# A change to a kernel

A Trainium2 kernel in Tile for eight cores. Each change is traced through the code before it is run; then its result is given, and at the end why.

## The inputs

From the reference program:

~~~python
kernel_name = 'mk_adaln_d1_jaxref_r8_efa4a6'
~~~

The reference program's inputs, by name, type and shape, before any split over the cores:

~~~text
L0_attn_x: bfloat16 [2, 1024, 256]
L0_attn_g_norm: bfloat16 [256]
L0_attn_Wq: bfloat16 [256, 2048]
L0_attn_Wkv: bfloat16 [256, 256]
L0_attn_Wout: bfloat16 [2048, 256]
L0_attn_g_out: bfloat16 [256]
L0_ffn_router_w: bfloat16 [8, 256]
L0_ffn_w1: bfloat16 [8, 352, 256]
L0_ffn_w2: bfloat16 [8, 256, 176]
L0_c: bfloat16 [2, 256]
L0_wmod: bfloat16 [256, 1536]
~~~

## The kernel

This version passes the check below.

~~~python
import concourse.tile as tile
import concourse.bass as bass
from concourse import mybir
from concourse.masks import make_identity
BF = mybir.dt.bfloat16
F16 = mybir.dt.float16
F32 = mybir.dt.float32
U32 = mybir.dt.uint32
AF = mybir.ActivationFunctionType
OP = mybir.AluOpType
AX = mybir.AxisListType
ET = mybir.EngineType
_ALL = ("core_a", "core_b", "hbm")
GROUPS = [list(range(8))]
def input_shard_spec():
    return {
        "L0_attn_x": (None, _ALL, None),
        "L0_ffn_w1": (_ALL, None, None),
        "L0_ffn_w2": (_ALL, None, None),
    }
def kernel(tc, ins, outs):
    nc = tc.nc
    from contextlib import ExitStack
    with ExitStack() as ctx:
        sb = ctx.enter_context(tc.sbuf_pool(name="sb", bufs=1))
        wk = ctx.enter_context(tc.sbuf_pool(name="wk", bufs=2))
        dram = ctx.enter_context(tc.tile_pool(name="dram", bufs=1, space=bass.MemoryType.DRAM))
        psS = ctx.enter_context(tc.psum_pool(name="psS", bufs=3))
        psO = ctx.enter_context(tc.psum_pool(name="psO", bufs=2))
        psM = ctx.enter_context(tc.psum_pool(name="psM", bufs=3))
        modd = dram.tile([4, 2, 256], F32, name="modd")
        every = [sb.tile([128, 8, 258], F16, name=f"every{b}") for b in range(2)]
        W1 = sb.tile([128, 4, 1408], BF, name="W1")
        W2d = dram.tile([8, 2, 88, 256], BF, name="W2d")
        fall = [sb.tile([128, 8, 258], BF, name="fall0")]
        fpart = [sb.tile([32, 8, 256], BF, name=f"fpart{i}") for i in range(4)]
        fslow = [sb.tile([128, 8, 256], BF, name=f"fslow{b}") for b in range(2)]
        cc = ctx.enter_context(tc.collective(
            replica_groups=GROUPS, sems=11,
            shared_outs=[every[0][:], every[1][:], W1[:], W2d[:], fall[0][:], *(t[:] for t in fpart), fslow[0][:], fslow[1][:]]))
        _body(tc, nc, ins, outs[0], sb, wk, psS, psO, psM, every, W1, W2d, modd, fall, fpart, fslow, cc)
def _body(tc, nc, ins, out, sb, wk, psS, psO, psM, every, W1, W2d, modd, fall, fpart, fslow, cc):
    from contextlib import ExitStack
    order = ExitStack()
    order.enter_context(tc.manual_schedule(engines={ET.PE, ET.Activation, ET.DVE, ET.Pool, ET.SP}))
    x_d, wmod_d, c_d = ins["L0_attn_x"], ins["L0_wmod"], ins["L0_c"]
    V, S, G, PE = nc.vector, nc.scalar, nc.gpsimd, nc.tensor
    def pm(shape, dt=F32, name="pm"):
        return psM.tile(shape, dt, tag="pm", name=name)
    def pS(shape, dt=F32, name="s"):
        return psS.tile(shape, dt, tag="s", name=name)
    def pO(shape, dt=F32, name="o"):
        return psO.tile(shape, dt, tag="o", name=name)
    x = sb.tile([128, 2, 256], BF, name="x")
    nc.sync.dma_start(out=x[:], in_=x_d.rearrange("b p c -> p b c"))
    cT = sb.tile([128, 2, 2], BF, name="cT")
    nc.scalar.dma_start(out=cT[:], in_=c_d.rearrange("b (k p) -> p b k", p=128))
    wm0 = sb.tile([128, 2, 512], BF, name="wm0")
    wmr = wmod_d.rearrange("(k p) n -> p k n", p=128)
    for cols in (slice(256, 512), slice(0, 256)):
        nc.sync.dma_start(out=wm0[:, :, cols], in_=wmr[:, :, cols])
    gn = sb.tile([128, 2], BF, name="gn")
    nc.sync.dma_start(out=gn[:], in_=ins["L0_attn_g_norm"].rearrange("(k p) -> p k", p=128))
    wkv = sb.tile([128, 2, 256], BF, name="wkv")
    nc.sync.dma_start(out=wkv[:], in_=ins["L0_attn_Wkv"].rearrange("(k p) n -> p k n", p=128))
    wq = sb.tile([128, 2, 2048], BF, name="wq")
    wqr = ins["L0_attn_Wq"].rearrange("(k p) n -> p k n", p=128)
    for i in range(2):
        nc.sync.dma_start(out=wq[:, :, 1024 * i:1024 * i + 1024], in_=wqr[:, :, 1024 * i:1024 * i + 1024])
    w1o = sb.tile([88, 4, 256], BF, name="w1o")
    nc.sync.dma_start(out=w1o[:], in_=ins["L0_ffn_w1"][0].rearrange("(t p) c -> p t c", p=88))
    w2o = sb.tile([128, 2, 176], BF, name="w2o")
    nc.sync.dma_start(out=w2o[:], in_=ins["L0_ffn_w2"][0].rearrange("(t p) c -> p t c", p=128))
    rw8 = sb.tile([8, 256], BF, name="rw8")
    nc.sync.dma_start(out=rw8[:], in_=ins["L0_ffn_router_w"][:, :])
    go = sb.tile([128, 2], BF, name="go")
    nc.sync.dma_start(out=go[:], in_=ins["L0_attn_g_out"].rearrange("(k p) -> p k", p=128))
    dz = sb.tile([128, 512], BF, name="dz")
    V.memset(dz[:], 0.0)
    mhalf = sb.tile([128, 4], F32, name="mhalf")
    V.memset(mhalf[:], -0.5)
    send = [sb.tile([128, 258], F16, name=f"send{b}") for b in range(2)]
    for b in range(2):
        V.memset(send[b][:, 256:258], 1.0)
    warm = sb.tile([128, 1], F32, name="warm")
    S.activation(out=warm[:], in_=dz[:, 0:1], func=AF.Tanh)
    idb = sb.tile([128, 128], BF, name="idb")
    make_identity(nc, idb[:])
    idh = sb.tile([128, 128], F16, name="idh")
    V.tensor_copy(idh[:], idb[:])
    iota8 = sb.tile([128, 8], F32, name="iota8")
    G.iota(iota8[:], [[1, 8]], base=0, channel_multiplier=0, allow_small_or_imprecise_dtypes=True)
    ones = sb.tile([128, 1], BF, name="ones")
    V.memset(ones[:], 1.0)
    dps = pS([128, 512], name="dummy")
    def dummies(n, w=512):
        for _ in range(n):
            PE.matmul(dps[:, 0:w], dz[:, 0:128], dz[:, 0:w], start=True, stop=True)
    dummies(6)
    def stats(src, name):
        st = sb.tile([128, 6], F32, name="st_" + name)
        V.bn_stats(st[:], src)
        mv = sb.tile([128, 2], F32, name="mv_" + name)
        V.bn_aggr(mv[:], st[:])
        return mv
    def rsq(out_ap, src, eps):
        n = src.shape[-1]
        e = wk.tile([128, n], F32, name="rsq_e", bufs=6)
        V.tensor_scalar(e[:], src, eps, None, OP.add)
        G.tensor_tensor(out_ap, e[:], mhalf[:, 0:n], OP.pow)
    r1 = [sb.tile([128, 1], F32, name=f"r1_{b}") for b in range(2)]
    xc = [sb.tile([128, 256], F32, name=f"xc{b}") for b in range(2)]
    st0 = sb.tile([128, 6], F32, name="st_h1_0")
    V.bn_stats(st0[:], x[:, 0, :])
    th = sb.tile([128, 2, 2], F32, name="th")
    S.activation(out=th[:], in_=cT[:], func=AF.Tanh, scale=0.5)
    chc = sb.tile([128, 2, 2], F32, name="chc")
    V.tensor_scalar(chc[:], cT[:], 0.5, None, OP.mult)
    mv0 = sb.tile([128, 2], F32, name="mv_h1_0")
    V.bn_aggr(mv0[:], st0[:])
    sc = sb.tile([128, 2, 2], F16, name="sc")
    V.scalar_tensor_tensor(sc[:], th[:], 1.0, chc[:], OP.add, OP.mult)
    rsq(r1[0][:], mv0[:, 1:2], 1e-5)
    V.tensor_scalar(xc[0][:], x[:, 0, :], mv0[:, 0:1], None, OP.subtract)
    def mod_mm(dst, b, w, col):
        for k in range(2):
            PE.matmul(dst, sc[:, b, k:k + 1].to_broadcast([128, 128]), w[:, k, col:col + dst.shape[-1]],
                      start=(k == 0), stop=(k == 1))
    CA = [None, None]
    SA = [None, None]
    for b in range(2):
        al = pO if b == 0 else pS
        CA[b] = al([128, 256], name=f"ca{b}")
        mod_mm(CA[b][:], b, wm0, 256)
        SA[b] = al([128, 256], name=f"sa{b}")
        mod_mm(SA[b][:], b, wm0, 0)
    dummies(6, 256)
    xnT = [[sb.tile([128, 128], F16, name=f"xnT{b}{k}") for k in range(2)] for b in range(2)]
    epsk = [sb.tile([128, 1], F32, name=f"epsk{b}") for b in range(2)]
    epsq = [sb.tile([128, 1], F32, name=f"epsq{b}") for b in range(2)]
    r2 = [sb.tile([128, 1], F32, name=f"r2_{b}") for b in range(2)]
    z = [sb.tile([128, 256], F32, name=f"z{b}") for b in range(2)]
    hh = [sb.tile([128, 256], F32, name=f"h{b}") for b in range(2)]
    hs = [sb.tile([128, 1], F32, name=f"hs{b}") for b in range(2)]
    xn = [sb.tile([128, 256], F16, name=f"xn{b}") for b in range(2)]
    def z_op(b):
        V.scalar_tensor_tensor(z[b][:], CA[b][:], 1.0, xc[b][:], OP.add, OP.mult)
    def h_op(b):
        V.scalar_tensor_tensor(hh[b][:], z[b][:], r1[b][:], SA[b][:], OP.mult, OP.add, accum_out=hs[b][:])
    def hs_op(b):
        V.tensor_scalar(hs[b][:], hs[b][:], 1.0 / 256, None, OP.mult)
    def xn_op(b):
        V.tensor_scalar(xn[b][:], hh[b][:], hs[b][:], None, OP.subtract)
    gnf = sb.tile([128, 2], F32, name="gnf")
    def xnT_op(b):
        tp = [pm([128, 128], F16, name=f"xnT_ps{k}") for k in range(2)]
        for k in range(2):
            PE.transpose(tp[k][:], xn[b][:, k * 128:(k + 1) * 128], idh[:])
        S.activation(out=xnT[b][0][:], in_=tp[0][:], func=AF.Copy, scale=gnf[:, 0:1])
        V.tensor_scalar(xnT[b][1][:], tp[1][:], gnf[:, 1:2], None, OP.mult)
    def h_stats(b):
        h_stats2(b, stats(hh[b][:], f"h2_{b}"))
    def h_stats2(b, mv):
        rsq(r2[b][:], mv[:, 1:2], 1e-5)
        V.tensor_scalar(epsk[b][:], mv[:, 1:2], 1e-5, 6.25e-14, OP.add, OP.mult)
        V.tensor_scalar(epsq[b][:], mv[:, 1:2], 1e-5, 2.0 ** -12 * 1e-12, OP.add, OP.mult)
    KV = [None, None]
    RK = [sb.tile([128, 1], F32, name=f"rk{b}") for b in range(2)]
    ssk = [sb.tile([128, 1], F32, name=f"ssk{b}") for b in range(2)]
    kn = [sb.tile([128, 128], F16, name=f"kn{b}") for b in range(2)]
    def kv_mm(b):
        KV[b] = pm([128, 256], name="kv_ps")
        for k in range(2):
            PE.matmul(KV[b][:], xnT[b][k][:], wkv[:, k, :], start=(k == 0), stop=(k == 1))
        sqk = sb.tile([128, 128], F32, name=f"sqk{b}")
        S.activation(out=sqk[:], in_=KV[b][:, 0:128], func=AF.Square, scale=0.25, accum_out=ssk[b][:])
    def v_op(b):
        V.tensor_scalar(send[b][:, 128:256], KV[b][:, 128:256], r2[b][:], None, OP.mult)
    ok = sb.tile([128, 48], F32, name="ok")
    def k_check(b):
        V.scalar_tensor_tensor(send[b][:, 257:258], ssk[b][:], RK[b][:], RK[b][:], OP.mult, OP.mult)
    def q_check(b, j, ss, r):
        c = ok[:, 16 * b + 4 * j:16 * b + 4 * j + 4]
        G.tensor_tensor(c, ss, r, OP.mult)
        G.tensor_tensor(c, c, r, OP.mult)
    def kn_op(b):
        V.tensor_scalar(kn[b][:], KV[b][:, 0:128], RK[b][:], None, OP.mult)
    def kT_op(b):
        kt = pm([128, 128], F16, name="kT_ps")
        PE.transpose(kt[:], kn[b][:], idh[:])
        V.tensor_copy(send[b][:, 0:128], kt[:])
    def head_send(b):
        cc.remote_dma_broadcast_einops(every[b][:], send[b][:], remote_sem=cc.sems[b], repeat="R p f -> S p R f")
        cc.wait_inc(cc.sems[b], 16, acquire=[every[b][:]])
    qT = [[sb.tile([128, 4, 128], F16, name=f"qT{b}{j}") for j in range(4)] for b in range(2)]
    def q_mm(b, j, alloc):
        qp = alloc([128, 4, 128], name="q_ps")
        for k in range(2):
            PE.matmul(qp[:], xnT[b][k][:], wq[:, k, j * 512:(j + 1) * 512], start=(k == 0), stop=(k == 1))
        return qp
    def q_rest(b, j, qp):
        sq = wk.tile([128, 4, 128], F32, name="sq")
        S.activation(out=sq[:], in_=qp[:], func=AF.Square, scale=0.25)
        yield
        yield
        ss = wk.tile([128, 4], F32, name="ss", bufs=4)
        V.tensor_reduce(ss[:], sq[:], axis=AX.X, op=OP.add)
        yield
        r = wk.tile([128, 4], F32, name="rq", bufs=4)
        rsq(r[:], ss[:], epsq[b][:])
        yield
        yield
        yield
        yield
        qn = wk.tile([128, 4, 128], F16, name="qn", bufs=3)
        V.tensor_tensor(qn[:], qp[:], r[:].unsqueeze(2).to_broadcast([128, 4, 128]), OP.mult)
        yield
        yield
        tp = pm([128, 4, 128], F16, name="qT_ps")
        for h in range(4):
            PE.transpose(tp[:, h, :], qn[:, h, :], idh[:])
        yield
        V.tensor_copy(qT[b][j][:], tp[:])
        q_check(b, j, ss[:], r[:])
        yield
    def q_chunk(b, j):
        qp = q_mm(b, j, pm)
        yield
        yield from q_rest(b, j, qp)
    def run(g, n=99):
        for _ in range(n):
            if next(g, 0) == 0:
                return
    st1 = sb.tile([128, 6], F32, name="st_h1_1")
    V.bn_stats(st1[:], x[:, 1, :])
    z_op(0)
    mv1 = sb.tile([128, 2], F32, name="mv_h1_1")
    V.bn_aggr(mv1[:], st1[:])
    h_op(0)
    rsq(r1[1][:], mv1[:, 1:2], 1e-5)
    V.tensor_copy(gnf[:], gn[:])
    hs_op(0)
    V.tensor_scalar(xc[1][:], x[:, 1, :], mv1[:, 0:1], None, OP.subtract)
    xn_op(0)
    sth = sb.tile([128, 6], F32, name="st_h2_0")
    V.bn_stats(sth[:], hh[0][:])
    xnT_op(0)
    mvh = sb.tile([128, 2], F32, name="mv_h2_0")
    V.bn_aggr(mvh[:], sth[:])
    z_op(1)
    h_stats2(0, mvh)
    kv_mm(0)
    q0 = q_mm(0, 0, pO)
    ss = sb.tile([128, 4], F32, name="ss0")
    sq = sb.tile([128, 4, 128], F32, name="sq0")
    rq = sb.tile([128, 4], F32, name="rq0")
    qn = sb.tile([128, 4, 128], F16, name="qn0")
    for h in range(4):
        S.activation(out=sq[:, h, :], in_=q0[:, h, :], func=AF.Square, scale=0.25, accum_out=ss[:, h:h + 1])
    rsq(RK[0][:], ssk[0][:], epsk[0][:])
    v_op(0)
    rsq(rq[:, 0:2], ss[:, 0:2], epsq[0][:])
    kn_op(0)
    k_check(0)
    rsq(rq[:, 2:4], ss[:, 2:4], epsq[0][:])
    kT_op(0)
    head_send(0)
    q1 = q_mm(0, 1, pO)
    wm1 = sb.tile([128, 2, 1024], BF, name="wm1")
    V.memset(wm1[0:1, 0, 0:1], 0.0)
    nc.sync.dma_start(out=wm1[:], in_=wmr[:, :, 512:1536])
    w1t = sb.tile([128, 2, 352], BF, name="w1t")
    w2t = sb.tile([88, 2, 256], BF, name="w2t")
    W2 = sb.tile([128, 11, 256], BF, name="W2")
    rwT = sb.tile([128, 2, 8], BF, name="rwT")
    p1 = pm([128, 2, 352], BF, name="w1_ps")
    for k in range(2):
        for t in range(4):
            PE.transpose(p1[:, k, t * 88:(t + 1) * 88], w1o[:, t, k * 128:(k + 1) * 128], idb[0:88, 0:88])
    def q0_norm(i):
        V.tensor_tensor(qn[:, 2 * i:2 * i + 2, :], q0[:, 2 * i:2 * i + 2, :],
                        rq[:, 2 * i:2 * i + 2].unsqueeze(2).to_broadcast([128, 2, 128]), OP.mult)
        qt0 = pm([128, 2, 128], F16, name="qT_ps")
        for h in range(2):
            PE.transpose(qt0[:, h, :], qn[:, 2 * i + h, :], idh[:])
        return qt0
    q1r = q_rest(0, 1, q1)
    run(q1r, 1)
    qt0 = q0_norm(0)
    S.activation(out=w1t[:], in_=p1[:], func=AF.Copy)
    p2 = pm([88, 2, 256], BF, name="w2_ps")
    for t in range(2):
        for hh_ in range(2):
            PE.transpose(p2[:, t, hh_ * 128:(hh_ + 1) * 128], w2o[:, hh_, t * 88:(t + 1) * 88], idb[:])
    V.tensor_copy(qT[0][0][:, 0:2, :], qt0[:])
    S.activation(out=w2t[:], in_=p2[:], func=AF.Copy)
    rt = pm([128, 2, 8], BF, name="rw_ps")
    for k in range(2):
        PE.transpose(rt[:, k, :], rw8[:, k * 128:(k + 1) * 128], idb[0:8, 0:8])
    S.activation(out=rwT[:], in_=rt[:], func=AF.Copy)
    qt0 = q0_norm(1)
    q_check(0, 0, ss[:], rq[:])
    V.tensor_copy(qT[0][0][:, 2:4, :], qt0[:])
    h_op(1)
    run(q1r, 2)
    hs_op(1)
    run(q1r, 4)
    xn_op(1)
    def head_b():
        xnT_op(1)
        yield
        yield
        h_stats(1)
        yield
        yield
        kv_mm(1)
        yield
        yield
        rsq(RK[1][:], ssk[1][:], epsk[1][:])
        yield
        yield
        v_op(1)
        k_check(1)
        yield
        kn_op(1)
        yield
        yield
        yield
        kt = pm([128, 128], F16, name="kT_ps")
        PE.transpose(kt[:], kn[1][:], idh[:])
        yield
        yield
        V.tensor_copy(send[1][:, 0:128], kt[:])
        head_send(1)
        V.tensor_copy(wo[0:1, 0, 0:1], send[1][0:1, 0:1])
        nc.sync.dma_start(out=wo[:], in_=ins["L0_attn_Wout"].rearrange("(k p) n -> p k n", p=128))
        yield
    wo = sb.tile([128, 16, 256], BF, name="wo")
    esel = sb.tile([128, 1408], F16, name="esel")
    wpad = [sb.tile([128, 128], F16, name=f"wpad{b}") for b in range(2)]
    def esel_prep():
        for b in range(2):
            G.memset(wpad[b][:], 0.0)
        G.memset(esel[:], 1.0)
        for _ in range(8):
            yield
        G.affine_select(out=esel[:], in_=esel[:], pattern=[[1, 1408]], compare_op=OP.is_ge, fill=0.0, base=0, channel_multiplier=-176)
        for _ in range(8):
            yield
        G.affine_select(out=esel[:], in_=esel[:], pattern=[[-1, 1408]], compare_op=OP.is_ge, fill=0.0, base=175, channel_multiplier=176)
        yield
    W2g = sb.tile([128, 11, 256], F16, name="W2g")
    def w2_scale():
        for m in range(11):
            G.tensor_tensor(W2g[:, m, :], W2[:, m, :], GB[:, 1, :], OP.mult)
            yield
    MR = sb.tile([128, 4, 2, 256], F32, name="MR")
    G1, GB, SB, CB = (MR[:, v, :, :] for v in range(4))
    def mod_late():
        col = pm([128, 4, 2, 2], name="col")
        mms = [(v, k, kc) for v in range(4) for k in range(2) for kc in range(2)]
        for v, k, kc in mms:
            c0 = (0, 768, 256, 512)[v] + 128 * k
            PE.matmul(col[:, v, :, k], wm1[:, kc, c0:c0 + 128], sc[:, :, kc],
                      start=((v, k, kc) == mms[0]), stop=((v, k, kc) == mms[-1]), skip_group_check=True)
            if k == 1 and kc == 1 and v in (0, 1, 2):
                yield
        yield
        yield
        f = sb.tile([128, 4, 2, 2], F32, name="fs_f")
        u = sb.tile([128, 2, 2, 2], F32, name="fs_u")
        V.tensor_scalar(u[:], col[:, 0:2], -0.25, 0.25, OP.max, OP.min)
        s = sb.tile([128, 2, 2, 2], F32, name="fs_s")
        V.tensor_scalar(s[:], col[:, 0:2], 0.0, 0.5, OP.is_ge, OP.mult)
        V.tensor_tensor(u[:], col[:, 0:2], u[:], OP.subtract)
        V.tensor_copy(f[:, 2, :, :], col[:, 2, :, :])
        V.tensor_scalar(f[:, 3, :, :], col[:, 3, :, :], 1.0, None, OP.add)
        yield
        V.scalar_tensor_tensor(f[:, 0:2], s[:], -0.25, u[:], OP.add, OP.add)
        yield
        V.tensor_tensor(f[:, 0, :, :], f[:, 0, :, :], go[:].unsqueeze(1).to_broadcast([128, 2, 2]), OP.mult)
        yield
        hi = sb.tile([128, 16], F16, name="fs_hi")
        V.tensor_copy(hi[:], f[:].rearrange("p v b k -> p (v b k)"))
        yield
        lo = sb.tile([128, 16], F16, name="fs_lo")
        V.tensor_tensor(lo[:], f[:].rearrange("p v b k -> p (v b k)"), hi[:], OP.subtract)
        yield
        yield
        m = pm([16, 128], name="m1")
        PE.matmul(m[:], hi[:], idh[:], start=True, stop=False)
        PE.matmul(m[:], lo[:], idh[:], start=False, stop=True)
        yield
        rows = sb.tile([16, 128], F32, name="rows")
        V.tensor_copy(rows[:], m[:])
        nc.sync.dma_start(out=modd[:].rearrange("v b (k c) -> (v b k) c", k=2), in_=rows[:])
        nc.sync.dma_start(out=MR[:], in_=modd[:].unsqueeze(0).to_broadcast([128, 4, 2, 256]))
        yield
    def expert_send():
        cc.remote_dma_broadcast_einops(
            W1[:].rearrange("p a (r i) -> p a r i", r=8), w1t[:].rearrange("p k (a i) -> p (k a) i", a=2),
            remote_sem=cc.sems[2], repeat="R p a i -> S p a R i")
        yield
        cc.remote_dma_broadcast_einops(
            W2d[:], w2t[:], remote_sem=cc.sems[3], repeat="R p t h -> S R t p h")
        cc.wait_inc(cc.sems[2], 16, acquire=[W1[:]])
        yield
    def w2_load():
        cc.wait_inc(cc.sems[3], 16, acquire=[W2d[:]])
        nc.sync.dma_start(out=W2[:], in_=W2d[:].rearrange("r t p h -> (r t p) h").rearrange("(m q) h -> q m h", q=128))
        yield
    OT = [sb.tile([128, 16, 128], F16, name=f"OT{b}") for b in range(2)]
    Y = [None, None]
    def outproj(b, heads):
        for h in heads:
            PE.matmul(Y[b][:], OT[b][:, h, :], wo[:, h, :], start=(h == 0), stop=(h == 15))
    def group_norm(g, o, on):
        i = 2 * (g % 2)
        rl = wk.tile([128, 2, 1], F32, name="rl")
        V.reciprocal(rl[:], o[:, :, 128:129])
        V.tensor_tensor(on[:, i:i + 2, :], o[:, :, 0:128], rl[:].to_broadcast([128, 2, 128]), OP.mult)
    def group_post(b, g, o, on):
        yield
        group_norm(g, o, on)
        yield
        if g % 2 == 0 and not (b == 1 and g == 6):
            return
        hs_ = range(4) if g != 7 or b == 0 else range(2, 4)
        if b == 1 and g == 6:
            hs_ = range(2)
        yield
        if not (b == 1 and g >= 6):
            yield
        tp = pm([128, len(hs_), 128], F16, name="oT_ps")
        for a, h in enumerate(hs_):
            PE.transpose(tp[:, a, :], on[:, h, :], idh[:])
        yield
        h0 = 4 * (g // 2) + hs_[0]
        V.tensor_copy(OT[b][:, h0:h0 + len(hs_), :], tp[:])
        yield
    X1 = sb.tile([128, 2, 256], F32, name="X1")
    hT = [sb.tile([128, 2, 128], F16, name=f"hT{b}") for b in range(2)]
    wT = [sb.tile([128, 128], F16, name=f"wT{b}") for b in range(2)]
    def post_ln(b):
        y = Y[b]
        mv = stats(y[:], f"o1_{b}")
        r = sb.tile([128, 1], F32, name=f"ro1_{b}")
        rsq(r[:], mv[:, 1:2], 1e-5)
        t = wk.tile([128, 256], F32, name="t_o")
        V.scalar_tensor_tensor(t[:], y[:], mv[:, 0:1], G1[:, b, :], OP.subtract, OP.mult)
        yield
        yield
        V.scalar_tensor_tensor(X1[:, b, :], t[:], r[:], x[:, b, :], OP.mult, OP.add)
        mv2 = stats(X1[:, b, :], f"o2_{b}")
        rr = sb.tile([128, 1], F32, name=f"ro2_{b}")
        rsq(rr[:], mv2[:, 1:2], 1e-5)
        t2 = wk.tile([128, 256], F32, name="t_o2")
        V.scalar_tensor_tensor(t2[:], X1[:, b, :], mv2[:, 0:1], CB[:, b, :], OP.subtract, OP.mult)
        yield
        yield
        h = wk.tile([128, 256], F16, name="h_o")
        V.scalar_tensor_tensor(h[:], t2[:], rr[:], SB[:, b, :], OP.mult, OP.add)
        yield
        yield
        yield
        tp = [pm([128, 128], F16, name=f"hT_ps{k}") for k in range(2)]
        for k in range(2):
            PE.transpose(tp[k][:], h[:, k * 128:(k + 1) * 128], idh[:])
        S.activation(out=hT[b][:, 0, :], in_=tp[0][:], func=AF.Copy)
        V.tensor_copy(hT[b][:, 1, :], tp[1][:])
        yield
        yield
    def router(b, scale=0.25):
        lp = pm([128, 8], name="lg_ps")
        for k in range(2):
            PE.matmul(lp[:], hT[b][:, k, :], rwT[:, k, :], start=(k == 0), stop=(k == 1))
        yield
        m8 = wk.tile([128, 8], F32, name="m8")
        i8 = wk.tile([128, 8], U32, name="i8")
        V.max_with_indices(m8[:], i8[:], lp[:])
        d = wk.tile([128, 1], F32, name="dlt")
        V.tensor_tensor(d[:], m8[:, 0:1], m8[:, 1:2], OP.subtract)
        e = wk.tile([128, 2, 8], F32, name="e12")
        V.tensor_tensor(e[:], iota8[:].unsqueeze(1).to_broadcast([128, 2, 8]),
                        i8[:, 0:2].unsqueeze(2).to_broadcast([128, 2, 8]), OP.is_equal)
        tt = wk.tile([128, 1], F32, name="tt")
        S.activation(out=tt[:], in_=d[:], func=AF.Tanh, scale=0.5)
        yield
        ed = wk.tile([128, 8], F32, name="ed")
        V.tensor_tensor(ed[:], e[:, 0, :], e[:, 1, :], OP.subtract)
        es = wk.tile([128, 8], F32, name="es")
        V.tensor_tensor(es[:], e[:, 0, :], e[:, 1, :], OP.add)
        yield
        V.scalar_tensor_tensor(wpad[b][:, 0:8], ed[:], tt[:], es[:], OP.mult, OP.add)
        yield
        yield
        wp = pm([128, 128], F16, name="wT_ps")
        PE.transpose(wp[:], wpad[b][:], idh[:])
        yield
        V.tensor_scalar(wT[b][:], wp[:], scale, None, OP.mult)
        yield
    act = [sb.tile([128, 11, 128], BF, name=f"act{b}") for b in range(2)]
    wr = sb.tile([128, 11, 128], BF, name="wr")
    def moe_a_mm(j0, c):
        gu = pm([128, 2, 2, 128], name="gu_ps")
        for a in range(2):
            for i in range(c):
                for k in range(2):
                    PE.matmul(gu[:, a, i, :], W1[:, 2 * k + a, (j0 + i) * 128:(j0 + i + 1) * 128], hT[0][:, k, :],
                              start=(k == 0 and i == 0 and a == 0), stop=(k == 1 and i == c - 1 and a == 1),
                              skip_group_check=True)
        return gu
    def moe_a_evac(c, gu):
        t = wk.tile([128, 2, 128], F32, name="ta", bufs=3)
        S.activation(out=t[:, 0:c, :], in_=gu[:, 0, 0:c, :], func=AF.Tanh, scale=0.5)
        ub = wk.tile([128, 2, 128], BF, name="uba", bufs=6)
        S.activation(out=ub[:, 0:c, :], in_=gu[:, 1, 0:c, :], func=AF.Copy)
        return t, ub
    def moe_a_s(c, gu, t):
        s1 = wk.tile([128, 2, 128], BF, name="sa_", bufs=6)
        V.scalar_tensor_tensor(s1[:, 0:c, :], t[:, 0:c, :], 1.0, gu[:, 0, 0:c, :], OP.add, OP.mult)
        return s1
    def moe_a_act(j0, c, s1, ub):
        u1 = wk.tile([128, 2, 128], BF, name="ua_", bufs=3)
        G.tensor_tensor(u1[:, 0:c, :], ub[:, 0:c, :], wr[:, j0:j0 + c, :], OP.mult)
        G.tensor_tensor(act[0][:, j0:j0 + c, :], s1[:, 0:c, :], u1[:, 0:c, :], OP.mult)
    half = []
    ready = []
    def moe_a_pairs(js):
        for j0 in js:
            gu = moe_a_mm(j0, 2)
            yield
            t, ub = moe_a_evac(2, gu)
            yield
            half.append((j0, 2, moe_a_s(2, gu, t), ub))
            yield
    def moe_a_w():
        for m0, n in CH:
            wp = pm([128, 4, 128], name="w_ps")
            for i in range(n):
                PE.matmul(wp[:, i, :], esel[:, (m0 + i) * 128:(m0 + i + 1) * 128], wT[0][:],
                          start=(i == 0), stop=(i == n - 1), skip_group_check=True)
            yield
            S.activation(out=wr[:, m0:m0 + n, :], in_=wp[:, 0:n, :], func=AF.Copy)
            ready.append(m0 + n)
            yield
    def moe_a_products():
        for _ in range(4):
            while not (half and ready and ready[-1] > half[0][0]):
                yield
            moe_a_act(*half.pop(0))
            yield
    CH = [(0, 4), (4, 4), (8, 3)]
    def moe_half(b, a, m0, n, dst):
        for i in range(n):
            for k in range(2):
                PE.matmul(dst[:, i, :], W1[:, 2 * k + a, (m0 + i) * 128:(m0 + i + 1) * 128], hT[b][:, k, :],
                          start=(k == 0 and i == 0), stop=(k == 1 and i == n - 1), skip_group_check=True)
    def moe_silu(m0, n, alloc):
        gp = alloc([128, 4, 128], name="g_ps")
        moe_half(1, 0, m0, n, gp)
        s1 = wk.tile([128, 4, 128], BF, name="s1", bufs=3)
        S.activation(out=s1[:, 0:n, :], in_=gp[:, 0:n, :], func=AF.Silu)
        return s1
    def moe_g(b, m0, n, alloc):
        gp = alloc([128, 4, 128], name="g_ps")
        moe_half(b, 0, m0, n, gp)
        t = wk.tile([128, 4, 128], F32, name="mt", bufs=3)
        S.activation(out=t[:, 0:n, :], in_=gp[:, 0:n, :], func=AF.Tanh, scale=0.5)
        return gp, t
    def moe_u(b, m0, n, alloc):
        up = alloc([128, 4, 128], name="u_ps")
        moe_half(b, 1, m0, n, up)
        ub = wk.tile([128, 4, 128], BF, name="ub", bufs=3)
        S.activation(out=ub[:, 0:n, :], in_=up[:, 0:n, :], func=AF.Copy)
        return ub
    def moe_s(m0, n, gp, t):
        s1 = wk.tile([128, 4, 128], BF, name="s1", bufs=3)
        V.scalar_tensor_tensor(s1[:, 0:n, :], t[:, 0:n, :], 1.0, gp[:, 0:n, :], OP.add, OP.mult)
        return s1
    def moe_m(m0, n, s1, ub):
        m1 = wk.tile([128, 4, 128], BF, name="m1_", bufs=3)
        V.tensor_tensor(m1[:, 0:n, :], s1[:, 0:n, :], ub[:, 0:n, :], OP.mult)
        return m1
    def moe_w(b, m0, n, alloc):
        wp = alloc([128, 4, 128], name="w_ps")
        for i in range(n):
            PE.matmul(wp[:, i, :], esel[:, (m0 + i) * 128:(m0 + i + 1) * 128], wT[b][:],
                      start=(i == 0), stop=(i == n - 1), skip_group_check=True)
        return wp
    def down_mm(b, y2, m0, n):
        w = W2g if b else W2
        for m in range(m0, m0 + n):
            PE.matmul(y2[:], act[b][:, m, :], w[:, m, :], start=(m == 0), stop=(m == 10))
    fins = [sb.tile([128, 258], BF, name="fin0")]
    def guard():
        for b in range(2):
            V.tensor_copy(ok[:, 32 + 8 * b:40 + 8 * b], every[b][:, :, 257])
            yield
        V.tensor_scalar(ok[:], ok[:], 4.0, None, OP.is_le)
        yield
        V.memset(fins[0][:, 257:258], 0.0)
        V.tensor_reduce(fins[0][:, 256:257], ok[:], axis=AX.X, op=OP.min)
        yield
    def fin_send(b, fin, dst, sem):
        cc.remote_dma_broadcast_einops(dst[:], fin[:], remote_sem=sem, repeat="R p f -> S p R f")
        cc.wait_inc(sem, 16, acquire=[dst[:]])
        nc.sync.dma_start(out=out[b].rearrange("(r p) c -> p r c", p=128), in_=dst[:, :, 0:256])
    def fin_op(b, y2):
        fh = sb.tile([128, 256], BF, name="finh")
        for i in range(4):
            rows = slice(32 * i, 32 * i + 32)
            V.tensor_tensor(fh[rows, :], y2[rows, :], X1[rows, b, :], OP.add)
            sem = cc.sems[(5, 8, 9, 10)[i]]
            cc.remote_dma_broadcast_einops(fpart[i][:], fh[rows, :], remote_sem=sem, repeat="R p f -> S p R f")
            cc.wait_inc(sem, 16, acquire=[fpart[i][:]])
        for i in range(4):
            nc.sync.dma_start(out=out[b].rearrange("(r i p) c -> i p r c", i=4, p=32)[i], in_=fpart[i][:])
    steps = [(b, g, j) for b in range(2) for g in range(8) for j in range(4)]
    N = len(steps)
    P = [None] * N
    def qk(i):
        b, g, j = steps[i]
        s = pS([128, 2, 2, 128], name="s")
        for u in range(2):
            PE.matmul(s[:, u, :, :], every[b][:, 2 * j + u, 0:128], qT[b][g // 2][:, 2 * (g % 2):2 * (g % 2) + 2, :],
                      start=(u == 0), stop=(u == 1), skip_group_check=True)
        p = wk.tile([128, 2, 2, 128], BF, name="p", bufs=4)
        S.activation(out=p[:], in_=s[:], func=AF.Exp)
        P[i] = p
    def chain(*gs):
        for g in gs:
            yield from g
    def post_a():
        Y[0] = pm([128, 256], name="y_ps0")
        outproj(0, range(12))
        yield
        outproj(0, range(12, 16))
        yield
        yield from post_ln(0)
        active.append(chain(router(0), moe_a_w()))
        active.append(chain(moe_a_pairs((0, 2, 4, 6))))
        active.append(moe_a_products())
    starts = {
        0: [q1r, q_chunk(0, 2), head_b()],
        6: [esel_prep(), q_chunk(0, 3)],
        13: [mod_late()],
        4: [expert_send()],
        18: [w2_load()],
        14: [q_chunk(1, 0)],
        20: [q_chunk(1, 1)],
        25: [q_chunk(1, 2)],
        30: [q_chunk(1, 3)],
        36: [post_a()],
        39: [w2_scale()],
        48: [guard()],
    }
    active = []
    qk(0)
    qk(1)
    o = None
    for i in range(N):
        b, g, j = steps[i]
        if i + 2 < N:
            qk(i + 2)
        if j == 0:
            o = pO([128, 2, 129], name="o")
        for u in range(2):
            for h in range(2):
                PE.matmul(o[:, h, :], P[i][:, u, h, :], every[b][:, 2 * j + u, 128:257],
                          start=(j == 0 and u == 0 and h == 0), stop=(j == 3 and u == 1 and h == 1),
                          skip_group_check=True)
        if j == 3:
            if g % 2 == 0:
                on = wk.tile([128, 4, 128], F16, name="on")
            active.insert(0, group_post(b, g, o, on))
        active += starts.get(i, [])
        for f in list(active):
            if next(f, 0) == 0:
                active.remove(f)
    dps2 = pS([128, 512], name="dummy2")
    def dummies2(n, w=512):
        for _ in range(n):
            PE.matmul(dps2[:, 0:w], dz[:, 0:128], dz[:, 0:w], start=True, stop=True)
    last, *others = active
    run(last, 2)
    Y[1] = pS([128, 256], name="y_ps1")
    outproj(1, range(10))
    run(last, 1)
    outproj(1, range(10, 14))
    run(last)
    outproj(1, range(14, 16))
    S.activation(out=warm[:], in_=dz[:, 0:1], func=AF.Silu)
    ln = post_ln(1)
    for f in others:
        run(f)
    gu4 = moe_a_mm(8, 2)
    gu5 = moe_a_mm(10, 1)
    t5, ub5 = moe_a_evac(1, gu5)
    t4, ub4 = moe_a_evac(2, gu4)
    run(ln, 1)
    s5 = moe_a_s(1, gu5, t5)
    moe_a_act(10, 1, s5, ub5)
    ua4 = wk.tile([128, 2, 128], BF, name="ua_", bufs=3)
    G.tensor_tensor(ua4[:], ub4[:], wr[:, 8:10, :], OP.mult)
    run(ln, 2)
    s4 = moe_a_s(2, gu4, t4)
    G.tensor_tensor(act[0][:, 8:10, :], s4[:], ua4[:], OP.mult)
    run(ln, 2)
    y2a = pO([128, 256], name="y2_ps")
    down_mm(0, y2a, 0, 8)
    dummies2(8)
    run(ln, 3)
    down_mm(0, y2a, 8, 3)
    run(ln)
    rt = router(1, 0.5)
    run(rt, 1)
    (a0, n0), (a1, n1), (a2, n2) = CH
    ysb = wk.tile([128, 256], F32, name="ysb")
    S.activation(out=ysb[:], in_=y2a[:], func=AF.Copy)
    t_f = wk.tile([128, 256], F32, name="t_f")
    G.tensor_tensor(t_f[:], ysb[:], GB[:, 0, :], OP.mult)
    G.tensor_tensor(fins[0][:, 0:256], t_f[:], X1[:, 0, :], OP.add)
    fin_send(0, fins[0], fall[0], cc.sems[4])
    run(rt, 1)
    s0 = moe_silu(a0, n0, pS)
    run(rt, 3)
    u0 = moe_u(1, a0, n0, pS)
    s1_ = moe_silu(a1, n1, pS)
    run(rt)
    def w_rows(m0, n):
        wp = moe_w(1, m0, n, pm)
        wrb = wk.tile([128, 4, 128], BF, name="wrb", bufs=3)
        S.activation(out=wrb[:, 0:n, :], in_=wp[:, 0:n, :], func=AF.Copy)
        return wrb
    def act_op(m0, n, m, w):
        V.tensor_tensor(act[1][:, m0:m0 + n, :], m[:, 0:n, :], w[:, 0:n, :], OP.mult)
    u1 = pO([128, 4, 128], name="u_ps")
    moe_half(1, 1, a1, n1, u1)
    w0 = w_rows(a0, n0)
    m0_ = moe_m(a0, n0, s0, u0)
    m1_ = moe_m(a1, n1, s1_, u1)
    act_op(a0, n0, m0_, w0)
    s2_ = moe_silu(a2, n2, pO)
    w1 = w_rows(a1, n1)
    w2 = w_rows(a2, n2)
    u2 = pS([128, 4, 128], name="u_ps")
    moe_half(1, 1, a2, n2, u2)
    m2_ = moe_m(a2, n2, s2_, u2)
    act_op(a1, n1, m1_, w1)
    act_op(a2, n2, m2_, w2)
    bad = sb.tile([128, 1], BF, name="bad")
    okr = sb.tile([128, 1], F32, name="okr")
    V.tensor_reduce(okr[:], fall[0][:, :, 256], axis=AX.X, op=OP.min)
    V.tensor_scalar(bad[:], okr[:], 1.0, None, OP.is_lt)
    y2 = pS([128, 256], name="y2_ps")
    down_mm(1, y2, 0, 11)
    nbad = pm([1, 1], name="nbad")
    PE.matmul(nbad[:], bad[:], ones[:], start=True, stop=True)
    fin_op(1, y2)
    nbi = sb.tile([1, 1], mybir.dt.int32, name="nbi")
    V.tensor_copy(nbi[:], nbad[:])
    order.close()
    rv = nc.values_load(nbi[0:1, 0:1], min_val=0, max_val=128)
    def slow_attention(b):
        for h in range(16):
            sp = [pS([128, 4, 128], name="s") for _ in range(2)]
            m2 = wk.tile([128, 2], F32, name="sl_m2")
            for u in range(2):
                PE.matmul(sp[u][:], qT[b][h // 4][:, h % 4, :], every[b][:, 4 * u:4 * u + 4, 0:128], start=True, stop=True)
                V.tensor_reduce(m2[:, u:u + 1], sp[u][:], axis=AX.XY, op=OP.max)
            nm = wk.tile([128, 1], F32, name="sl_nm")
            V.tensor_tensor(nm[:], m2[:, 0:1], m2[:, 1:2], OP.max)
            V.tensor_scalar(nm[:], nm[:], -1.0, None, OP.mult)
            p = wk.tile([128, 8, 128], F16, name="sl_p")
            l2 = wk.tile([128, 2], F32, name="sl_l2")
            for u in range(2):
                S.activation(out=p[:, 4 * u:4 * u + 4, :], in_=sp[u][:], func=AF.Exp, bias=nm[:], accum_out=l2[:, u:u + 1])
            rl = wk.tile([128, 1], F32, name="sl_rl")
            V.tensor_tensor(rl[:], l2[:, 0:1], l2[:, 1:2], OP.add)
            V.reciprocal(rl[:], rl[:])
            tp = pm([128, 8, 128], F16, name="sl_pT")
            for k in range(8):
                PE.transpose(tp[:, k, :], p[:, k, :], idh[:])
            pT = wk.tile([128, 8, 128], F16, name="sl_pTs")
            V.tensor_copy(pT[:], tp[:])
            o = pO([128, 128], name="sl_o")
            for k in range(8):
                PE.matmul(o[:], pT[:, k, :], every[b][:, k, 128:256], start=(k == 0), stop=(k == 7))
            on = wk.tile([128, 128], F16, name="sl_on")
            V.tensor_scalar(on[:], o[:], rl[:], None, OP.mult)
            tp2 = pm([128, 128], F16, name="sl_oT")
            PE.transpose(tp2[:], on[:], idh[:])
            V.tensor_copy(OT[b][:, h, :], tp2[:])
    with tc.If(rv > 0):
        for b in range(2):
            slow_attention(b)
            Y[b] = pm([128, 256], name="sl_y")
            outproj(b, range(16))
            run(post_ln(b))
            run(router(b))
            for m0, n in CH:
                g = moe_g(b, m0, n, pS)
                u = moe_u(b, m0, n, pS)
                w = moe_w(b, m0, n, pO)
                ms = moe_m(m0, n, moe_s(m0, n, *g), u)
                V.tensor_tensor(act[b][:, m0:m0 + n, :], ms[:, 0:n, :], w[:, 0:n, :], OP.mult)
            y2 = pO([128, 256], name="sl_y2")
            for m in range(11):
                PE.matmul(y2[:], act[b][:, m, :], W2[:, m, :], start=(m == 0), stop=(m == 10))
            t = wk.tile([128, 256], F32, name="t_f")
            V.tensor_tensor(t[:], y2[:], GB[:, b, :], OP.mult)
            fin = sb.tile([128, 256], BF, name=f"sl_fin{b}")
            V.tensor_tensor(fin[:], t[:], X1[:, b, :], OP.add)
            fin_send(b, fin, fslow[b], cc.sems[6 + b])
~~~

## The check

Each version is built for the chip and then run in the instruction-level simulator with its race detector on. The run must end, and the outputs must be finite and agree with the reference within bounds. A version can fail by a data race, a semaphore race, a deadlock, NaN or inf, wrong values, a read of memory that it has not written, or a refusal by the build. The simulator fills memory that was never written with NaN and refuses most reads of bytes that still belong to an earlier tile. Tile gives a tile its slot at its first write; tiles of one tag take their slots in the order in which the code first writes them, while other ready work may be reordered; a deadlock over slots is found when the kernel is built. The race detector takes semaphore waits and drains, with what follows from them, as order. Queue order serves between TensorE's matmuls and transposes, except in the row-tile case below; on another engine it does not order a compute instruction's write after an earlier compute instruction's read, whatever the distance. It also counts as data races, when nothing orders them, two engines on one PSUM bank and 32-partition quadrant, reads included; two matmuls from different row tiles of one tiling mode into one bank and quadrant; and two Pool instructions in which different Q7 cores both read or both write the same 16 partitions, the cores being counted from each operand's start partition. A wait on an engine's compute instruction covers its earlier compute instructions. Most reads of SBUF or PSUM bytes last written under another tensor's name are refused, padding included.

## Change 1, to the kernel above

~~~diff
--- before.py
+++ after.py
@@ -29,14 +29,14 @@
         psO = ctx.enter_context(tc.psum_pool(name="psO", bufs=2))
         psM = ctx.enter_context(tc.psum_pool(name="psM", bufs=3))
         modd = dram.tile([4, 2, 256], F32, name="modd")
-        every = [sb.tile([128, 8, 258], F16, name=f"every{b}") for b in range(2)]
+        every = [sb.tile([128, 8, 131], F32, name="every0"), sb.tile([128, 8, 258], F16, name="every1")]
         W1 = sb.tile([128, 4, 1408], BF, name="W1")
         W2d = dram.tile([8, 2, 88, 256], BF, name="W2d")
         fall = [sb.tile([128, 8, 258], BF, name="fall0")]
-        fpart = [sb.tile([32, 8, 256], BF, name=f"fpart{i}") for i in range(4)]
+        fpart = [sb.tile([64, 8, 256], BF, name=f"fpart{i}") for i in range(2)]
         fslow = [sb.tile([128, 8, 256], BF, name=f"fslow{b}") for b in range(2)]
         cc = ctx.enter_context(tc.collective(
-            replica_groups=GROUPS, sems=11,
+            replica_groups=GROUPS, sems=9,
             shared_outs=[every[0][:], every[1][:], W1[:], W2d[:], fall[0][:], *(t[:] for t in fpart), fslow[0][:], fslow[1][:]]))
         _body(tc, nc, ins, outs[0], sb, wk, psS, psO, psM, every, W1, W2d, modd, fall, fpart, fslow, cc)
 def _body(tc, nc, ins, out, sb, wk, psS, psO, psM, every, W1, W2d, modd, fall, fpart, fslow, cc):
@@ -52,13 +52,14 @@
     def pO(shape, dt=F32, name="o"):
         return psO.tile(shape, dt, tag="o", name=name)
     x = sb.tile([128, 2, 256], BF, name="x")
-    nc.sync.dma_start(out=x[:], in_=x_d.rearrange("b p c -> p b c"))
+    nc.sync.dma_start(out=x[:, 0, :], in_=x_d[0])
     cT = sb.tile([128, 2, 2], BF, name="cT")
     nc.scalar.dma_start(out=cT[:], in_=c_d.rearrange("b (k p) -> p b k", p=128))
     wm0 = sb.tile([128, 2, 512], BF, name="wm0")
     wmr = wmod_d.rearrange("(k p) n -> p k n", p=128)
-    for cols in (slice(256, 512), slice(0, 256)):
-        nc.sync.dma_start(out=wm0[:, :, cols], in_=wmr[:, :, cols])
+    nc.sync.dma_start(out=wm0[:, :, 256:512], in_=wmr[:, :, 256:512])
+    nc.sync.dma_start(out=wm0[:, :, 0:256], in_=wmr[:, :, 0:256])
+    nc.sync.dma_start(out=x[:, 1, :], in_=x_d[1])
     gn = sb.tile([128, 2], BF, name="gn")
     nc.sync.dma_start(out=gn[:], in_=ins["L0_attn_g_norm"].rearrange("(k p) -> p k", p=128))
     wkv = sb.tile([128, 2, 256], BF, name="wkv")
@@ -79,7 +80,10 @@
     V.memset(dz[:], 0.0)
     mhalf = sb.tile([128, 4], F32, name="mhalf")
     V.memset(mhalf[:], -0.5)
-    send = [sb.tile([128, 258], F16, name=f"send{b}") for b in range(2)]
+    send32 = sb.tile([128, 131], F32, name="send0")
+    every32 = every[0]
+    send = [send32[:].bitcast(F16), sb.tile([128, 258], F16, name="send1")]
+    every = [every32[:].bitcast(F16), every[1]]
     for b in range(2):
         V.memset(send[b][:, 256:258], 1.0)
     warm = sb.tile([128, 1], F32, name="warm")
@@ -165,33 +169,34 @@
         V.tensor_scalar(epsk[b][:], mv[:, 1:2], 1e-5, 6.25e-14, OP.add, OP.mult)
         V.tensor_scalar(epsq[b][:], mv[:, 1:2], 1e-5, 2.0 ** -12 * 1e-12, OP.add, OP.mult)
     KV = [None, None]
-    RK = [sb.tile([128, 1], F32, name=f"rk{b}") for b in range(2)]
-    ssk = [sb.tile([128, 1], F32, name=f"ssk{b}") for b in range(2)]
+    RK = [send32[:, 129:130], sb.tile([128, 1], F32, name="rk1")[:]]
+    ssk = [send32[:, 130:131], sb.tile([128, 1], F32, name="ssk1")[:]]
     kn = [sb.tile([128, 128], F16, name=f"kn{b}") for b in range(2)]
     def kv_mm(b):
         KV[b] = pm([128, 256], name="kv_ps")
         for k in range(2):
             PE.matmul(KV[b][:], xnT[b][k][:], wkv[:, k, :], start=(k == 0), stop=(k == 1))
         sqk = sb.tile([128, 128], F32, name=f"sqk{b}")
-        S.activation(out=sqk[:], in_=KV[b][:, 0:128], func=AF.Square, scale=0.25, accum_out=ssk[b][:])
+        S.activation(out=sqk[:], in_=KV[b][:, 0:128], func=AF.Square, scale=0.25, accum_out=ssk[b])
     def v_op(b):
         V.tensor_scalar(send[b][:, 128:256], KV[b][:, 128:256], r2[b][:], None, OP.mult)
     ok = sb.tile([128, 48], F32, name="ok")
     def k_check(b):
-        V.scalar_tensor_tensor(send[b][:, 257:258], ssk[b][:], RK[b][:], RK[b][:], OP.mult, OP.mult)
+        V.scalar_tensor_tensor(send[b][:, 257:258], ssk[b], RK[b], RK[b], OP.mult, OP.mult)
     def q_check(b, j, ss, r):
         c = ok[:, 16 * b + 4 * j:16 * b + 4 * j + 4]
         G.tensor_tensor(c, ss, r, OP.mult)
         G.tensor_tensor(c, c, r, OP.mult)
     def kn_op(b):
-        V.tensor_scalar(kn[b][:], KV[b][:, 0:128], RK[b][:], None, OP.mult)
+        V.tensor_scalar(kn[b][:], KV[b][:, 0:128], RK[b], None, OP.mult)
     def kT_op(b):
         kt = pm([128, 128], F16, name="kT_ps")
         PE.transpose(kt[:], kn[b][:], idh[:])
         V.tensor_copy(send[b][:, 0:128], kt[:])
     def head_send(b):
-        cc.remote_dma_broadcast_einops(every[b][:], send[b][:], remote_sem=cc.sems[b], repeat="R p f -> S p R f")
-        cc.wait_inc(cc.sems[b], 16, acquire=[every[b][:]])
+        dst, src = (every[1], send[1]) if b else (every32, send32)
+        cc.remote_dma_broadcast_einops(dst[:], src[:], remote_sem=cc.sems[b], repeat="R p f -> S p R f")
+        cc.wait_inc(cc.sems[b], 16, acquire=[dst[:]])
     qT = [[sb.tile([128, 4, 128], F16, name=f"qT{b}{j}") for j in range(4)] for b in range(2)]
     def q_mm(b, j, alloc):
         qp = alloc([128, 4, 128], name="q_ps")
@@ -233,38 +238,39 @@
                 return
     st1 = sb.tile([128, 6], F32, name="st_h1_1")
     V.bn_stats(st1[:], x[:, 1, :])
+    V.tensor_copy(gnf[:], gn[:])
     z_op(0)
+    h_op(0)
     mv1 = sb.tile([128, 2], F32, name="mv_h1_1")
     V.bn_aggr(mv1[:], st1[:])
-    h_op(0)
+    hs_op(0)
     rsq(r1[1][:], mv1[:, 1:2], 1e-5)
-    V.tensor_copy(gnf[:], gn[:])
-    hs_op(0)
-    V.tensor_scalar(xc[1][:], x[:, 1, :], mv1[:, 0:1], None, OP.subtract)
     xn_op(0)
     sth = sb.tile([128, 6], F32, name="st_h2_0")
     V.bn_stats(sth[:], hh[0][:])
     xnT_op(0)
     mvh = sb.tile([128, 2], F32, name="mv_h2_0")
     V.bn_aggr(mvh[:], sth[:])
-    z_op(1)
+    kv_mm(0)
     h_stats2(0, mvh)
-    kv_mm(0)
+    V.tensor_copy(kn[0][:], KV[0][:, 0:128])
     q0 = q_mm(0, 0, pO)
+    kt0 = pm([128, 128], F16, name="kT_ps")
+    PE.transpose(kt0[:], kn[0][:], idh[:])
     ss = sb.tile([128, 4], F32, name="ss0")
     sq = sb.tile([128, 4, 128], F32, name="sq0")
     rq = sb.tile([128, 4], F32, name="rq0")
     qn = sb.tile([128, 4, 128], F16, name="qn0")
     for h in range(4):
         S.activation(out=sq[:, h, :], in_=q0[:, h, :], func=AF.Square, scale=0.25, accum_out=ss[:, h:h + 1])
-    rsq(RK[0][:], ssk[0][:], epsk[0][:])
+    rsq(RK[0], ssk[0], epsk[0][:])
     v_op(0)
+    V.tensor_copy(send[0][:, 0:128], kt0[:])
+    head_send(0)
     rsq(rq[:, 0:2], ss[:, 0:2], epsq[0][:])
-    kn_op(0)
-    k_check(0)
+    V.tensor_scalar(xc[1][:], x[:, 1, :], mv1[:, 0:1], None, OP.subtract)
     rsq(rq[:, 2:4], ss[:, 2:4], epsq[0][:])
-    kT_op(0)
-    head_send(0)
+    z_op(1)
     q1 = q_mm(0, 1, pO)
     wm1 = sb.tile([128, 2, 1024], BF, name="wm1")
     V.memset(wm1[0:1, 0, 0:1], 0.0)
@@ -287,6 +293,7 @@
     q1r = q_rest(0, 1, q1)
     run(q1r, 1)
     qt0 = q0_norm(0)
+    h_op(1)
     S.activation(out=w1t[:], in_=p1[:], func=AF.Copy)
     p2 = pm([88, 2, 256], BF, name="w2_ps")
     for t in range(2):
@@ -301,7 +308,6 @@
     qt0 = q0_norm(1)
     q_check(0, 0, ss[:], rq[:])
     V.tensor_copy(qT[0][0][:, 2:4, :], qt0[:])
-    h_op(1)
     run(q1r, 2)
     hs_op(1)
     run(q1r, 4)
@@ -316,7 +322,7 @@
         kv_mm(1)
         yield
         yield
-        rsq(RK[1][:], ssk[1][:], epsk[1][:])
+        rsq(RK[1], ssk[1], epsk[1][:])
         yield
         yield
         v_op(1)
@@ -594,9 +600,13 @@
             PE.matmul(y2[:], act[b][:, m, :], w[:, m, :], start=(m == 0), stop=(m == 10))
     fins = [sb.tile([128, 258], BF, name="fin0")]
     def guard():
-        for b in range(2):
-            V.tensor_copy(ok[:, 32 + 8 * b:40 + 8 * b], every[b][:, :, 257])
-            yield
+        rk0 = every32[:, :, 129:130]
+        kk = wk.tile([128, 8, 1], F32, name="kk")
+        V.tensor_tensor(kk[:], every32[:, :, 130:131], rk0, OP.mult)
+        yield
+        V.tensor_tensor(ok[:, 32:40].unsqueeze(2), kk[:], rk0, OP.mult)
+        V.tensor_copy(ok[:, 40:48], every[1][:, :, 257])
+        yield
         V.tensor_scalar(ok[:], ok[:], 4.0, None, OP.is_le)
         yield
         V.memset(fins[0][:, 257:258], 0.0)
@@ -608,14 +618,14 @@
         nc.sync.dma_start(out=out[b].rearrange("(r p) c -> p r c", p=128), in_=dst[:, :, 0:256])
     def fin_op(b, y2):
         fh = sb.tile([128, 256], BF, name="finh")
-        for i in range(4):
-            rows = slice(32 * i, 32 * i + 32)
+        for i in range(2):
+            rows = slice(64 * i, 64 * i + 64)
             V.tensor_tensor(fh[rows, :], y2[rows, :], X1[rows, b, :], OP.add)
-            sem = cc.sems[(5, 8, 9, 10)[i]]
+            sem = cc.sems[(5, 8)[i]]
             cc.remote_dma_broadcast_einops(fpart[i][:], fh[rows, :], remote_sem=sem, repeat="R p f -> S p R f")
             cc.wait_inc(sem, 16, acquire=[fpart[i][:]])
-        for i in range(4):
-            nc.sync.dma_start(out=out[b].rearrange("(r i p) c -> i p r c", i=4, p=32)[i], in_=fpart[i][:])
+        for i in range(2):
+            nc.sync.dma_start(out=out[b].rearrange("(r i p) c -> i p r c", i=2, p=64)[i], in_=fpart[i][:])
     steps = [(b, g, j) for b in range(2) for g in range(8) for j in range(4)]
     N = len(steps)
     P = [None] * N
@@ -626,7 +636,11 @@
             PE.matmul(s[:, u, :, :], every[b][:, 2 * j + u, 0:128], qT[b][g // 2][:, 2 * (g % 2):2 * (g % 2) + 2, :],
                       start=(u == 0), stop=(u == 1), skip_group_check=True)
         p = wk.tile([128, 2, 2, 128], BF, name="p", bufs=4)
-        S.activation(out=p[:], in_=s[:], func=AF.Exp)
+        if b == 0:
+            for u in range(2):
+                S.activation(out=p[:, u], in_=s[:, u], func=AF.Exp, scale=every32[:, 2 * j + u, 129:130])
+        else:
+            S.activation(out=p[:], in_=s[:], func=AF.Exp)
         P[i] = p
     def chain(*gs):
         for g in gs:
@@ -763,11 +777,22 @@
     order.close()
     rv = nc.values_load(nbi[0:1, 0:1], min_val=0, max_val=128)
     def slow_attention(b):
+        kS = every[b]
+        if b == 0:
+            kS = W2g[:, 0:4, :].rearrange("p a (b c) -> p (a b) c", c=128)
+            for k in range(8):
+                kp = pm([128, 128], F16, name="sl_kp")
+                PE.transpose(kp[:], every[0][:, k, 0:128], idh[:])
+                ks = wk.tile([128, 128], F16, name="sl_ks")
+                V.tensor_scalar(ks[:], kp[:], every32[:, k, 129:130], None, OP.mult)
+                kp2 = pm([128, 128], F16, name="sl_kp")
+                PE.transpose(kp2[:], ks[:], idh[:])
+                V.tensor_copy(kS[:, k, :], kp2[:])
         for h in range(16):
             sp = [pS([128, 4, 128], name="s") for _ in range(2)]
             m2 = wk.tile([128, 2], F32, name="sl_m2")
             for u in range(2):
-                PE.matmul(sp[u][:], qT[b][h // 4][:, h % 4, :], every[b][:, 4 * u:4 * u + 4, 0:128], start=True, stop=True)
+                PE.matmul(sp[u][:], qT[b][h // 4][:, h % 4, :], kS[:, 4 * u:4 * u + 4, 0:128], start=True, stop=True)
                 V.tensor_reduce(m2[:, u:u + 1], sp[u][:], axis=AX.XY, op=OP.max)
             nm = wk.tile([128, 1], F32, name="sl_nm")
             V.tensor_tensor(nm[:], m2[:, 0:1], m2[:, 1:2], OP.max)
~~~

### Trace

1. The hunks, in diff order.
 - `every[0]` becomes F32 [128, 8, 131]; `fpart` goes from four [32, 8, 256] tiles to two [64, 8, 256]; `sems` goes from 11 to 9.
 - The load of `x` splits in two, with `x[:, 1, :]` after `wm0`.
 - `send32` F32 [128, 131] is new; `send[0]` and `every[0]` become F16 bitcasts.
 - `RK[0]` and `ssk[0]` become columns 129 and 130 of `send32`; `head_send` picks the tiles.
 - The batch-0 prologue is reordered. Raw K is copied to `kn[0]`, `kt0` takes tag `pm`, and `kn_op(0)`, `k_check(0)` and `kT_op(0)` are dropped. `h_op(1)` moves up.
 - `head_b` drops `[:]`.
 - `guard` forms batch 0's check from the gathered columns, with a new `kk`.
 - `fin_op` makes two trips of 64 rows on sems 5 and 8.
 - `qk` runs two Exp instructions with a pointer scale for b = 0.
 - `slow_attention(0)` rebuilds scaled K in `W2g`, with new tags for `sl_ks` and more `pm` tiles.

2. Layout of a batch-0 row. 131 × 4 = 524 bytes, which is 262 F16. K^T is F16 0:128 (bytes 0–255), V is 128:256 (256–511), the ones are 256:258 (512–515), RK is F32 column 129 (516–519) and ssk is column 130 (520–523). No fields overlap, and every F32 column starts on a multiple of 4. The attention reads `0:128` and `128:257`, so column 256 supplies the ones column as before.

3. Is every byte of `send32` written before the broadcast? `V.memset(send[b][:, 256:258], 1.0)` fills 512–515. `accum_out=ssk[b]` fills 520–523, and `rsq(RK[0], ssk[0], epsk[0][:])` on Pool fills 516–519. `v_op(0)` fills 256–511 and `V.tensor_copy(send[0][:, 0:128], kt0[:])` fills 0–255. All stand before `head_send(0)`, and all go to the one tile `send32`, whose name the bitcast keeps. Three engines write it; Tile makes the send wait on each. The transfer is F32 to F32, so nothing is cast. Two finite F16 values cannot form an F32 NaN, since the high half would need 0x7F80 or more, itself an F16 NaN. Closed.

4. Do the new scalars sit on the right partitions? `qk` uses `every[b][:, 2 * j + u, 0:128]` as the stationary operand, so the partitions of `s` are the key tokens of rank 2j+u. `RK[0]` comes from `KV[0]`, whose partitions are tokens, and arrives as `every32[p, r, 129]`. The scale `every32[:, 2 * j + u, 129:130]` is thus the factor of key p of rank 2j+u. Trip i = 0 takes ranks 0 and 1; j = 3 takes 6 and 7. exp(RK · (q·k)) equals exp(q·(k RK)), which the old code computed. V and the ones column are not scaled, correctly.

5. Is the Exp form legal? An ACTIVATE takes a [128, 1] pointer scale by the Trainium skill's ScalarE page. The output `p[:, u]` is [128, 2, 128] and the two halves cover all of `p`. Does the first Exp meet PE's second matmul in the same bank? Both matmuls precede both activations in the code, and Tile serialises same-bank pairs of two engines. The scale read follows `acquire=[dst[:]]`, with `dst` equal to `every32`. Closed.

6. Does raw K in F16 lose range? k is a projection of centred hidden values without the r2 factor. The hidden values come from a unit-variance norm with a modulation, so an ordinary weight draw keeps k far from 65504, and F16 rounding is relative as it was for scaled K. The drawn scales are not printed, so a little doubt stays. r2 belongs to K only through RK, whose `epsk` carries var + 1e-5 for the same reason; this algebra is unaltered.

7. Slots of `pm` (3): the two `xnT_ps` take slots 0 and 1, KV[0] slot 2, `kt0` slot 0, p1 slot 1, the first qt0 slot 2, p2 slot 0, rt slot 1, the second qt0 slot 2. `kt0` needs the ScalarE read of tp[0], already earlier. p1 needs the VectorE read of tp[1]. The first qt0 needs KV[0] free: the Square, the `kn[0]` copy and `v_op(0)` all precede. p2 needs the `send` copy of kt0, earlier on VectorE. The second qt0 needs `V.tensor_copy(qT[0][0][:, 0:2, :], qt0[:])`, which stands above it. No cycle.

8. Other slots. `pO`: q0 takes CA[0]'s slot after `z_op(0)`, q1 takes SA[0]'s after `h_op(0)`; both precede. `pS`: qk(0) takes the dummy's slot, qk(1) needs `z_op(1)` and qk(2) needs `h_op(1)`; both stand before the main loop. `rsq_e` has six buffers; the seventh waits for the first Pool pow, already early in Pool order.

9. Moved reads. `xc[1]` is now written just before the second `rq` rsq, and `z_op(1)` follows. `h_op(1)` follows z[1], with r1[1] from a pow after mv1. `gnf` is copied before `xnT_op(0)`. `hs_op(0)` follows `h_op(0)`. `x[:, 1, :]` is loaded by its own DMA before its bn_stats. Could `head_send(0)` ahead of the `rq` pows hang the cores? Its inputs depend on nothing after it, so each core sends before anything a peer waits for. Closed.

10. KV[0] is read by ScalarE (Square) and VectorE (copy, `v_op`). These are two engines on one bank, serialised by Tile. `kn[0]` is written by the copy before the transpose reads it.

11. `guard`: `every32[:, :, 130:131]`, `rk0` and `kk` are all [128, 8, 1], as is `ok[:, 32:40].unsqueeze(2)`. The value is ssk · RK², about 1, under the limit of 4. `ok[:, 40:48]` still comes from `every[1]` column 257, which `k_check(1)` writes. Columns 0–31 are still filled by `q_check`. The four yields remain four.

12. `fin_op`: i = 0 covers rows 0–63, i = 1 rows 64–127, through sems 5 and 8. With nine sems the indices are 0 to 8; 0–4 are in use elsewhere and 6, 7 serve the slow path, so none is shared. Output rows split as r, i, p = 8 × 2 × 64 = 1024, and `[i]` gives p r c = [64, 8, 256], equal to `fpart[i]`. VectorE writes `fh[64:128]` while the first send reads `fh[0:64]`: disjoint. The two inputs start in the same quadrant, and in any case `y2` is PSUM.

13. `slow_attention(0)`: `W2g[:, 0:4, :]` splits 256 into 2 × 128 and merges a and b into [128, 8, 128], contiguous. W2g's last fast read is `down_mm(1, …)`; the slow path uses `W2`, and Tile orders the overwrite. The transpose gives [token, d], the per-token RK multiplies, and the second transpose returns [d, token]. All F16, matching `idh`. Each `sl_kp` is read before its slot is needed by the third tile after.

14. Space: `fpart` falls by 8192 bytes a partition, `every0` grows by 64, `send0` by 8, `kk` by at most a few dozen bytes and `sl_ks` by 512. The total falls.

15. Nothing traced fails. The riskiest new access is the scalar carried in the F32 tail of the gathered row and read by Exp. It closes on `dst, src = (every[1], send[1]) if b else (every32, send32)` with its acquire of `dst[:]`, and on the writers in step 3. The remaining doubt is the magnitude of raw K and the handling of the bitcast views. A pass is forecast.

Verdict before the run: it passes the check (chance of passing: 85 in 100).

### Result

The version passed the check.

## Why change 1 passed

A near version produced NaN or inf:

~~~text
concourse.bass_interp.WorkerFailure: Worker process crashed during simulation: 5 (exit code 1)
Worker 5 raised bass_rust.NonfiniteError: send0_153 has 9 nan elements, 0.026836832061068704%
~~~

From that version to this one (the hunks that bear on the fault; 3 others are left out):

~~~diff
--- before.py
+++ after.py
@@ -30,5 +30,5 @@
         psM = ctx.enter_context(tc.psum_pool(name="psM", bufs=3))
         modd = dram.tile([4, 2, 256], F32, name="modd")
-        every = [sb.tile([128, 8, (262, 258)[b]], F16, name=f"every{b}") for b in range(2)]
+        every = [sb.tile([128, 8, 131], F32, name="every0"), sb.tile([128, 8, 258], F16, name="every1")]
         W1 = sb.tile([128, 4, 1408], BF, name="W1")
         W2d = dram.tile([8, 2, 88, 256], BF, name="W2d")
@@ -81,5 +81,8 @@
     mhalf = sb.tile([128, 4], F32, name="mhalf")
     V.memset(mhalf[:], -0.5)
-    send = [sb.tile([128, (262, 258)[b]], F16, name=f"send{b}") for b in range(2)]
+    send32 = sb.tile([128, 131], F32, name="send0")
+    every32 = every[0]
+    send = [send32[:].bitcast(F16), sb.tile([128, 258], F16, name="send1")]
+    every = [every32[:].bitcast(F16), every[1]]
     for b in range(2):
         V.memset(send[b][:, 256:258], 1.0)
@@ -167,6 +170,6 @@
         V.tensor_scalar(epsq[b][:], mv[:, 1:2], 1e-5, 2.0 ** -12 * 1e-12, OP.add, OP.mult)
     KV = [None, None]
-    RK = [send[0][:, 258:260].bitcast(F32), sb.tile([128, 1], F32, name="rk1")[:]]
-    ssk = [send[0][:, 260:262].bitcast(F32), sb.tile([128, 1], F32, name="ssk1")[:]]
+    RK = [send32[:, 129:130], sb.tile([128, 1], F32, name="rk1")[:]]
+    ssk = [send32[:, 130:131], sb.tile([128, 1], F32, name="ssk1")[:]]
     kn = [sb.tile([128, 128], F16, name=f"kn{b}") for b in range(2)]
     def kv_mm(b):
@@ -192,6 +195,7 @@
         V.tensor_copy(send[b][:, 0:128], kt[:])
     def head_send(b):
-        cc.remote_dma_broadcast_einops(every[b][:], send[b][:], remote_sem=cc.sems[b], repeat="R p f -> S p R f")
-        cc.wait_inc(cc.sems[b], 16, acquire=[every[b][:]])
+        dst, src = (every[1], send[1]) if b else (every32, send32)
+        cc.remote_dma_broadcast_einops(dst[:], src[:], remote_sem=cc.sems[b], repeat="R p f -> S p R f")
+        cc.wait_inc(cc.sems[b], 16, acquire=[dst[:]])
     qT = [[sb.tile([128, 4, 128], F16, name=f"qT{b}{j}") for j in range(4)] for b in range(2)]
     def q_mm(b, j, alloc):
~~~

The riskiest access is the broadcast of a row that mixes F16 K and V with two F32 numbers, RK and ssk. In `head_send` the line `dst, src = (every[1], send[1]) if b else (every32, send32)` moves batch 0's row under F32, so the tail is read as the numbers it holds. The K and V pairs are safe in that view: an F32 NaN or inf needs an upper half of 0x7F80 or above (sign aside), which is already an F16 NaN.

The near version declared `send0` as F16 with 262 columns and wrote RK and ssk through `bitcast(F32)`. An F32's low half is arbitrary mantissa bits; when its five exponent-position bits are all ones, it reads as an F16 NaN (or inf if the rest is zero). The message fits: 9 of 128 × 262 = 33536 elements is 0.0268368%. Of 256 low halves, about one in 32, or 8, should look so. The denominator is the whole tile, so the read is likely the broadcast's `send[b][:]`; the message does not name the instruction.

The message shows that `send0` was tested for finiteness as F16, since its percentage counts 33536 elements. In the near version F16 is both the tile's declared dtype and the dtype of the broadcast's read, and in this version both are F32, so the two runs do not tell which of the two decides. After arrival, attention's F16 reads stop at column 256, and the tail is read through `every32`. What the near version's bytes would do on a chip was not run.

The trace in hindsight. The forecast was right. Step 3 decided it: it listed every writer of `send32`, noted an F32 to F32 transfer, and showed that finite F16 pairs cannot form an F32 NaN. It did not state the opposite direction, F32 low halves read as F16, which is the near version's fault; step 2's column ranges do keep the F16 reads off that tail. Step 6 rested on a guess about the size of raw K, since the drawn scales are not printed; the pass settles that for the check's inputs, along with the doubt about the bitcast views in step 15. The slow path of step 13 need not have been entered, so the pass alone does not show that its values are right.

To carry over. When F32 scalars are packed into a 16-bit row that is sent whole, check under which dtype each full-row read sees them: declare the sent tile F32 and view the 16-bit part by bitcast, and check that the 16-bit reads stop short of the F32 columns.
